# A change to a kernel

A Trainium2 kernel in raw Bass. Each change is traced through the code before it is run; then its result is given, and at the end why.

## The inputs

From the reference program:

~~~python
kernel_name = 'mk_conv_preact_d1_conv_nchw2048_r2_a66e94'
_drawn_inputs = setup_inputs
def setup_inputs(seed: int=0):
    np.random.seed(seed)
    _w = jnp.asarray
    def _rec_inputs():
        import jax
        import jax.numpy as jnp
        _gk = jax.random.key(seed)
        x = -9.26e-05 + 0.9999 * jax.random.normal(jax.random.fold_in(_gk, 1), (4, 1024, 48, 48), jnp.float32)
        return x
    x = _rec_inputs()
    def _L0_conv_setup():
        import jax, jax.numpy as jnp
        import numpy as np
        N, C, H, WD = (4, 1024, 48, 48)
        KH = 9
        key = jax.random.key(seed)
        k1, k2, k3 = jax.random.split(key, 3)
        fea = jax.random.normal(k1, (N, C, H, WD), dtype=jnp.float32)
        W = jax.random.normal(k2, (C, C, KH, 1), dtype=jnp.float32) * 0.01
        b = jax.random.normal(k3, (C,), dtype=jnp.float32) * 0.01
        return {'fea': fea, 'W': W, 'b': b}
    _L0_conv_all = _L0_conv_setup()
    _L0_conv_in = {k: v for k, v in _L0_conv_all.items() if k in ('W', 'b')}
    del _L0_conv_all
    return {'x': x, 'L0_conv_W': _L0_conv_in['W'], 'L0_conv_b': _L0_conv_in['b']}
def setup_inputs(seed=0):
    import zlib
    import numpy as np
    out = dict(_drawn_inputs(seed))
    spreads = {}
    factors = {'L0_conv_b': 8.0}
    for name, (base, spread) in spreads.items():
        noise = np.random.default_rng([zlib.crc32(name.encode()), seed]).standard_normal(out[name].shape)
        drawn = base * np.exp(spread * noise) if base else spread * noise
        out[name] = jnp.asarray(drawn.astype(out[name].dtype))
    for name, factor in factors.items():
        out[name] = (out[name] * factor).astype(out[name].dtype)
    return out
~~~

## The kernel

This version passes the check below. Lines that stand in the diff are not repeated here, as marked.

~~~python
from contextlib import ExitStack
import numpy as np
import concourse.bass as bass
from concourse import mybir
from concourse.alu_op_type import AluOpType as ALU
F32 = mybir.dt.float32
# ... lines 7 to 32 stand in the diff
        def sem(name):
# ... lines 34 to 45 stand in the diff
        delta = sb("delta", [P, K * NI])
        spread = sb("spread", [P, K * NI])
        gn_mean = sb("gn_mean", [P, K * NI])
        gn_var = sb("gn_var", [P, K * NI])
        gn_root = sb("gn_root", [P, K * NI])
        gn_std = sb("gn_std", [P, K * NI])
# ... lines 52 to 71 stand in the diff
        stats_done = sem("stats_done")
        const_ready = sem("const_ready")
        bn_step = sem("bn_step")
        moments_ready = sem("moments_ready")
        mean_summed = sem("mean_summed")
        spread_ready = sem("spread_ready")
# ... lines 78 to 95 stand in the diff
        def _(sp):
# ... lines 97 to 223 stand in the diff
            dve.wait_ge(bn_step, 1)
            for q in range(0, P, GN_GROUP):
                dve.memset(group_avg[q:q + GN_GROUP, q:q + GN_GROUP], 1.0 / GN_GROUP)
# ... lines 227 to 234 stand in the diff
                    channel_stats((d_ring, x_ring)[g % 2], g, range(c * TC, (c + 1) * TC)).then_inc(stats_done, 1)
# ... lines 236 to 243 stand in the diff
                if k >= 1:
                    channel_moments(k - 1)
# ... lines 246 to 261 stand in the diff
            dve.scalar_tensor_tensor(out=delta[:, :], in0=spread[:, :], scalar=-0.5, in1=gn_var[:, :],
                                     op0=ALU.mult, op1=ALU.mult).then_inc(bn_step, 1)
# ... lines 264 to 390 stand in the diff
    ins = [nc.dram_tensor(name, a.shape, F32, kind="ExternalInput").ap() for name, a in arrays.items()]
    down_rows = nc.dram_tensor("down_rows", x_rows.shape, F32, kind="Internal").ap()
# ... lines 393 to 396 stand in the diff
~~~

## The check

Each version is built for the chip and then run in the instruction-level simulator with its race detector on. The run must end, and the outputs must be finite and agree with the reference within bounds. A version can fail by a data race, a semaphore race, a deadlock, NaN or inf, wrong values, a read of memory that it has not written, or a refusal by the build. The simulator fills memory that was never written with NaN and refuses most reads of bytes that still belong to an earlier tile. The race detector takes semaphore waits and drains, with what follows from them, as order. Queue order serves between TensorE's matmuls and transposes, except in the row-tile case below; on another engine it does not order a compute instruction's write after an earlier compute instruction's read, whatever the distance. It also counts as data races, when nothing orders them, two engines on one PSUM bank and 32-partition quadrant, reads included; two matmuls from different row tiles of one tiling mode into one bank and quadrant; and two Pool instructions in which different Q7 cores both read or both write the same 16 partitions, the cores being counted from each operand's start partition. A wait on an engine's compute instruction covers its earlier compute instructions. Most reads of SBUF or PSUM bytes last written under another tensor's name are refused, padding included.

## Change 1, to the kernel above

~~~diff
--- before.py
+++ after.py
@@ -7,26 +7,51 @@
 F32R = mybir.dt.float32r
 ACT = mybir.ActivationFunctionType
 P = 128
-SLOTS = 8
+K = 8
+KB = 4
+C = 1024
+H = 48
+NI = 4
+WIDTH = 48
+COLS = NI * WIDTH
+CHUNKS = 3
+W16 = WIDTH // CHUNKS
+Q = 64
+HALF = 512
+B32 = 32
+QUADS = 4
 GN_GROUP = 32
 GN_EPS = 1e-5
+BN_DIM = 6
+RING = 8
+GROUPS = H // RING
+LAST = GROUPS - 1
 STAT_CHUNKS = 4
-DVE_LO = 3
-WAVE = 5
-BN_DIM = 6
+TC = K // STAT_CHUNKS
+ROWS = H - 1
+STEPS = CHUNKS * ROWS * 2
+DOWN = CHUNKS * ROWS
+JOBS = STEPS + 1
+XN_SLOTS = 4
+ACT_QUADS = 2
+BANKS = 8
+W_TILES = 16
+W_POOL = 13
+XN_AHEAD = 2
+SLOT_AT = ((0, 0), (0, 1), (P, 1), (P, 0))
+PAIR_AT = ((0, 2), (0, 1), (1, 2), (P, 1))
+def row_of(i):
+    step = i // CHUNKS
+    return step + 1 if step < ROWS else 2 * ROWS - 1 - step
+def blocks_of(j):
+    return ((j + 1) % 2, j % 2)
+def first_done(i):
+    return 2 * i + 1
+def second_done(i):
+    return 2 * i + 2
+def members(j):
+    return [i for i in (j - 1, j) if 0 <= i < STEPS]
 def build(nc, x_rows, w_t, bias, down_rows, out_rows):
-    H, _, row_elems = x_rows.shape
-    K = w_t.shape[0]
-    C = w_t.shape[2]
-    NI = 4
-    COLS = row_elems // K
-    WIDTH = COLS // NI
-    GROUPS = H // SLOTS
-    STEPS = 2 * (H - 1)
-    TC = K // STAT_CHUNKS
-    LAST = GROUPS - 1
-    assert GROUPS % 2 == 0 and K == SLOTS
-    assert H % SLOTS == 0 and STEPS % 2 == 0 and C == K * P and 2 * COLS <= 512
     with ExitStack() as ctx:
         def sb(name, shape, dt=F32):
             return ctx.enter_context(nc.sbuf_tensor(name, shape, dt))
@@ -34,12 +59,12 @@
             return ctx.enter_context(nc.semaphore(name))
         w_hi = sb("w_hi", [P, K, C], F32R)
         w_lo = sb("w_lo", [P, K, C], F32R)
-        carry = sb("carry", [P, 2, K, 2, COLS], F32R)
-        xn = sb("xn", [P, 2, K * COLS])
-        x_ring = sb("x_ring", [P, SLOTS, K * COLS])
-        d_ring = sb("d_ring", [P, SLOTS, K * COLS])
-        work = sb("work", [P, K * COLS])
-        summed = sb("summed", [P, 2, COLS])
+        st_hi = sb("st_hi", [P, K, 2 * P], F32R)
+        st_lo = sb("st_lo", [P, K, 2 * P], F32R)
+        x_ring = sb("x_ring", [P, RING, K * COLS])
+        d_ring = sb("d_ring", [P, RING, K * COLS])
+        xn = sb("xn", [P, XN_SLOTS, K * Q])
+        turn = sb("turn", [P, max(2 * HALF, K * NI * GROUPS * BN_DIM)])
         bias_sb = sb("bias_sb", [P, K])
         group_avg = sb("group_avg", [P, P])
         moments = sb("moments", [P, K * NI, 2])
@@ -52,20 +77,59 @@
         gn_rstd = sb("gn_rstd", [P, K * NI])
         eps = sb("eps", [P, 1])
         table_probe = sb("table_probe", [P, 1])
-        bank = [ctx.enter_context(nc.psum_tensor(f"bank{m}", [P, 512], F32)) for m in range(K)]
-        bn = work[:, 0:K * NI * GROUPS * BN_DIM].rearrange("p (c s) -> p c s", c=K * NI)
-        act_part = work[:, :].rearrange("p (m c) -> p m c", m=K)
-        def tile(ring, slot, k):
-            return ring[:, slot, k * COLS:(k + 1) * COLS]
-        w_raw = [d_ring[:, k + 1, 0:C] for k in range(K - 1)] + [xn[:, 0, 0:C]]
+        bank = [ctx.enter_context(nc.psum_tensor(f"bank{b}", [P, HALF], F32)) for b in range(BANKS)]
+        blocks = turn[:, 0:ACT_QUADS * P]
+        channels = turn[:, HALF:2 * HALF].rearrange("p (k c) -> p k c", k=KB)
+        bn = turn[:, 0:K * NI * GROUPS * BN_DIM].rearrange("p (c s) -> p c s", c=K * NI)
+        raw_area = d_ring[:, 1:RING, :].rearrange("p r e -> p (r e)")
+        w_raw = [raw_area[:, t * HALF:(t + 1) * HALF] for t in range(W_TILES)]
+        def w_place(t):
+            o, n = divmod(t, K)
+            return o, KB * blocks_of(o)[n // KB] + n % KB
+        def w_order(o, k):
+            b = blocks_of(o).index(k // KB)
+            return K * o + KB * b + k % KB
+        def w_cols(w, o, k):
+            return w[:, k, o * HALF:(o + 1) * HALF]
+        def stat_cols(ring, i):
+            return ring[:, :, i * WIDTH:(i + 1) * WIDTH]
+        def x_chunk(h, c, k0=0, k1=K):
+            row = x_ring[:, h % RING, :].rearrange("p (k n w) -> p k n w", k=K, n=NI)
+            return row[:, k0:k1, :, c * W16:(c + 1) * W16]
+        def d_chunk(h, c, k0=0, k1=K):
+            row = d_ring[:, h % RING, :].rearrange("p (k c e) -> p k c e", k=K, c=CHUNKS)
+            return row[:, k0:k1, c, :]
+        def xn_chunk(i, k0=0, k1=K):
+            return xn[:, i % XN_SLOTS, :].rearrange("p (k e) -> p k e", k=K)[:, k0:k1, :]
         def by_image(ap):
-            return ap.rearrange("p (n w) -> p n w", w=WIDTH)
-        def spread_over_width(table, k):
-            return table[:, k * NI:(k + 1) * NI].unsqueeze(2).broadcast_to([P, NI, WIDTH])
+            return ap.rearrange("p k (n w) -> p k n w", n=NI)
+        def table(t, k0=0, k1=K):
+            v = t[:, :].rearrange("p (k n) -> p k n", k=K)[:, k0:k1, :]
+            return v.unsqueeze(3).broadcast_to([P, k1 - k0, NI, W16])
+        def slot(st, i, k0, k1):
+            base, parity = SLOT_AT[i % 4]
+            return st[:, k0:k1, base:base + P].rearrange("p k (c s) -> p k c s", s=2)[:, :, :, parity]
+        def stationary(st, j, k):
+            if len(members(j)) == 1:
+                return slot(st, members(j)[0], k, k + 1).rearrange("p k c -> p (k c)")
+            base, step = PAIR_AT[j % 4]
+            return st[:, k, base:base + P] if step == 1 else st[:, k, base:base + 2 * P - base:2]
+        def source(t, q, u):
+            return t[q * B32:(q + 1) * B32, u * P:(u + 1) * P].rearrange("p (k a) -> p k a", k=KB)
+        def target(q, u):
+            return channels[u * B32:(u + 1) * B32, :, q * B32:(q + 1) * B32]
+        def used(j):
+            return Q * len(members(j))
+        def product_of(j, i):
+            if j % 2 == 0:
+                half = members(j).index(i)
+                return channels[:, :, half * Q:(half + 1) * Q]
+            parity = SLOT_AT[i % 4][1]
+            return channels.rearrange("p k (c s) -> p k c s", s=2)[:, :, :, parity]
         stat_loaded = [[sem(f"stat_loaded{a}_{c}") for c in range(STAT_CHUNKS)] for a in range(2)]
         last_loaded = [sem(f"last_loaded{k}") for k in range(K)]
         bias_loaded = sem("bias_loaded")
-        w_loaded = [sem(f"w_loaded{k}") for k in range(K)]
+        w_loaded = [sem(f"w_loaded{t}") for t in range(W_TILES)]
         w_hi_ready = sem("w_hi_ready")
         w_lo_ready = sem("w_lo_ready")
         w_lo_rest_ready = sem("w_lo_rest_ready")
@@ -78,18 +142,24 @@
         var_summed = sem("var_summed")
         std_ready = sem("std_ready")
         gn_ready = sem("gn_ready")
-        x_loaded = [sem(f"x_loaded{j}") for j in range(SLOTS)]
-        d_loaded = [sem(f"d_loaded{j}") for j in range(SLOTS)]
-        d_stored = [sem(f"d_stored{j}") for j in range(SLOTS)]
-        out_stored = [sem(f"out_stored{j}") for j in range(SLOTS)]
+        first_centred = sem("first_centred")
+        first_row = sem("first_row")
+        first_hi = sem("first_hi")
+        first_lo = sem("first_lo")
+        x_loaded = [sem(f"x_loaded{j}") for j in range(RING)]
+        d_loaded = [sem(f"d_loaded{j}") for j in range(RING)]
+        d_stored = [sem(f"d_stored{j}") for j in range(RING)]
+        out_stored = [sem(f"out_stored{j}") for j in range(RING)]
         centred = sem("centred")
         xn_ready = sem("xn_ready")
-        psum_ready = sem("psum_ready")
-        act_ready = sem("act_ready")
-        sum_ready = sem("sum_ready")
-        row_ready = sem("row_ready")
+        acc_ready = sem("acc_ready")
+        blocks_ready = sem("blocks_ready")
+        blocks_moved = sem("blocks_moved")
+        direct_done = sem("direct_done")
+        rectified = sem("rectified")
+        y_ready = sem("y_ready")
         hi_ready = sem("hi_ready")
-        carry_ready = sem("carry_ready")
+        lo_ready = sem("lo_ready")
         out_ready = sem("out_ready")
         block = ctx.enter_context(nc.Block())
         @block.sync
@@ -97,127 +167,139 @@
             for g in range(LAST):
                 area = g % 2
                 ring = (d_ring, x_ring)[area]
-                h0 = H - SLOTS * (g + 1)
+                h0 = H - RING * (g + 1)
                 for c in range(STAT_CHUNKS):
                     if g >= 2:
                         sp.wait_ge(stats_done, (g - 2) * STAT_CHUNKS + c + 1)
                     cols = slice(c * TC * COLS, (c + 1) * TC * COLS)
                     sp.dma_start(ring[:, :, cols],
-                                 x_rows[h0:h0 + SLOTS, :, cols].rearrange("h p e -> p h e")
+                                 x_rows[h0:h0 + RING, :, cols].rearrange("h p e -> p h e")
                                  ).then_inc(stat_loaded[area][c], 16)
             for k in range(K):
                 if k % TC == 0:
                     sp.wait_ge(stats_done, (LAST - 2) * STAT_CHUNKS + k // TC + 1)
                 cols = slice(k * COLS, (k + 1) * COLS)
-                sp.dma_start(x_ring[:, :, cols], x_rows[0:SLOTS, :, cols].rearrange("h p e -> p h e")
+                sp.dma_start(x_ring[:, :, cols], x_rows[0:RING, :, cols].rearrange("h p e -> p h e")
                              ).then_inc(last_loaded[k], 16)
             sp.wait_ge(stats_done, LAST * STAT_CHUNKS)
-            for k in range(K):
-                sp.dma_start(w_raw[k], w_t[k]).then_inc(w_loaded[k], 16)
-            def down_row(g, j):
-                h = SLOTS * g + j
-                sp.wait_ge(xn_ready, K * h)
-                sp.dma_start(x_ring[:, j, :], x_rows[bass.ds(h + SLOTS, 1), :, :].rearrange("o p e -> p (o e)")
-                             ).then_inc(x_loaded[j], 16)
-                sp.wait_ge(row_ready, K * h + K)
-                sp.dma_start(down_rows[bass.ds(h, 1), :, :].rearrange("o p e -> p (o e)"), d_ring[:, j, :]
-                             ).then_inc(d_stored[j], 16)
-            sp.wait_ge(row_ready, K)
-            with sp.Fori(0, GROUPS - 1) as g:
-                for j in range(SLOTS):
-                    down_row(g, j)
-            def up_row(back, j, load_x, load_d):
-                done = SLOTS * back + SLOTS - j
-                h = (back * -SLOTS) + (H - SLOTS + j)
-                sp.wait_ge(out_ready, K * done)
-                sp.dma_start(out_rows[bass.ds(h, 1), :, :].rearrange("o p e -> p (o e)"), x_ring[:, j, :]
-                             ).then_inc(out_stored[j], 16)
-                if load_d:
-                    sp.wait_ge(d_stored[j], 16 * (GROUPS - 1))
-                    sp.dma_start(d_ring[:, j, :],
-                                 down_rows[bass.ds(h - SLOTS, 1), :, :].rearrange("o p e -> p (o e)")
-                                 ).then_inc(d_loaded[j], 16)
-                if load_x:
-                    above = (j + 1) % SLOTS
-                    stored = back + 1 if j < SLOTS - 1 else back
-                    sp.wait_ge(out_stored[above], 16 * stored)
-                    sp.dma_start(x_ring[:, above, :],
-                                 x_rows[bass.ds(h + 1 - SLOTS, 1), :, :].rearrange("o p e -> p (o e)")
-                                 ).then_inc(x_loaded[above], 16)
-            for j in reversed(range(SLOTS)):
-                up_row(0, j, j < SLOTS - 1, True)
-            with sp.Fori(1, GROUPS - 1) as back:
-                for j in reversed(range(SLOTS)):
-                    up_row(back, j, True, True)
-            for j in reversed(range(1, SLOTS)):
-                up_row(GROUPS - 1, j, j == SLOTS - 1, False)
-            for k in range(K):
-                sp.wait_ge(out_ready, K * (H - 1) + k + 1)
-                sp.dma_start(out_rows[0, :, k * COLS:(k + 1) * COLS], tile(x_ring, 0, k)).then_inc(out_stored[0], 16)
-            sp.wait_ge(out_stored[0], 16 * (GROUPS - 1 + K))
-            for j in range(1, SLOTS):
-                sp.wait_ge(out_stored[j], 16 * GROUPS)
+            for t in range(W_TILES):
+                o, k = w_place(t)
+                sp.dma_start(w_raw[t], w_t[k, :, o * HALF:(o + 1) * HALF]
+                             ).then_inc(w_loaded[t], 16)
+            sp.wait_ge(first_row, 4)
+            sp.dma_start(down_rows[0, :, :], d_ring[:, 0, :]).then_inc(d_stored[0], 16)
+            sp.dma_start(x_ring[:, 0, :], x_rows[RING, :, :]).then_inc(x_loaded[0], 16)
+            for h in range(1, H - RING):
+                sp.wait_ge(y_ready, second_done(CHUNKS * h - 1))
+                sp.dma_start(down_rows[h, :, :], d_ring[:, h % RING, :]).then_inc(d_stored[h % RING], 16)
+                sp.dma_start(x_ring[:, h % RING, :], x_rows[h + RING, :, :]).then_inc(x_loaded[h % RING], 16)
+            for h in reversed(range(H)):
+                sp.wait_ge(out_ready, CHUNKS * (H - h))
+                sp.dma_start(out_rows[h, :, :], x_ring[:, h % RING, :]).then_inc(out_stored[h % RING], 16)
+                if h >= RING:
+                    sp.wait_ge(d_stored[h % RING], 16 * LAST)
+                    sp.dma_start(d_ring[:, h % RING, :], down_rows[h - RING, :, :]).then_inc(d_loaded[h % RING], 16)
+                above = h + 1
+                if RING <= above < H:
+                    sp.wait_ge(out_stored[above % RING], 16 * ((H - 1 - above) // RING + 1))
+                    sp.dma_start(x_ring[:, above % RING, :], x_rows[above - RING, :, :]
+                                 ).then_inc(x_loaded[above % RING], 16)
+            for r in range(RING):
+                sp.wait_ge(out_stored[r], 16 * GROUPS)
         @block.gpsimd
         def _(pool):
-            for k in range(K - DVE_LO):
-                pool.wait_ge(w_hi_ready, k + 1)
-                pool.tensor_tensor(w_lo[:, k, :], w_raw[k], w_hi[:, k, :].bitcast(F32),
+            for t in range(W_POOL):
+                o, k = w_place(t)
+                pool.wait_ge(w_hi_ready, t + 1)
+                pool.tensor_tensor(w_cols(w_lo, o, k), w_raw[t], w_cols(w_hi, o, k).bitcast(F32),
                                    ALU.subtract).then_inc(w_lo_ready, 1)
             pool.wait_ge(gn_ready, 1)
-            def normalise(g, j, reloaded, reused):
-                h = SLOTS * g + j
-                if reloaded:
-                    pool.wait_ge(x_loaded[j], 16 * g)
-                for k in range(K):
-                    if reused:
-                        pool.wait_ge(row_ready, K * (h - 2) + k + 1)
-                    dst = by_image(tile(xn, j % 2, k))
-                    pool.tensor_tensor(dst, by_image(tile(x_ring, j, k)), spread_over_width(gn_mean, k),
-                                       ALU.subtract).then_inc(centred, 1)
-                    pool.wait_ge(centred, K * (h - 1) + k + 1)
-                    pool.tensor_tensor(dst, dst, spread_over_width(gn_rstd, k), ALU.mult).then_inc(xn_ready, 1)
-            for j in range(1, SLOTS):
-                if j == 2:
-                    pool.wait_ge(w_lo_rest_ready, DVE_LO)
-                normalise(0, j, False, j > 2)
-            with pool.Fori(1, GROUPS) as g:
-                for j in range(SLOTS):
-                    normalise(g, j, True, True)
-            def output(back, j, loaded, made=carry_ready):
-                done = SLOTS * back + SLOTS - j
-                if loaded:
-                    pool.wait_ge(x_loaded[j], 16 * (GROUPS - 1 + back))
-                for k in range(K):
-                    pool.wait_ge(made, K * (H - 2 + done) + k + 1)
-                    pool.tensor_tensor(tile(x_ring, j, k), tile(x_ring, j, k), tile(d_ring, j, k),
-                                       ALU.add).then_inc(out_ready, 1)
-            for j in reversed(range(SLOTS)):
-                output(0, j, False)
-            with pool.Fori(1, GROUPS - 1) as back:
-                for j in reversed(range(SLOTS)):
-                    output(back, j, True)
-            for j in reversed(range(1, SLOTS)):
-                output(GROUPS - 1, j, True)
-            output(GROUPS - 1, 0, True, row_ready)
+            def normalise(i):
+                h, c = row_of(i), i % CHUNKS
+                if h >= RING:
+                    pool.wait_ge(x_loaded[h % RING], 16 * (h // RING))
+                if i >= XN_SLOTS:
+                    pool.wait_ge(y_ready, second_done(i - XN_SLOTS))
+                dst = by_image(xn_chunk(i))
+                pool.tensor_tensor(dst, x_chunk(h, c), table(gn_mean), ALU.subtract).then_inc(centred, 1)
+                pool.wait_ge(centred, i + 1)
+                pool.tensor_tensor(dst, dst, table(gn_rstd), ALU.mult).then_inc(xn_ready, 1)
+            def output(i):
+                h, c = row_of(i), i % CHUNKS
+                if h < H - RING:
+                    pool.wait_ge(x_loaded[h % RING], 16 * (LAST + (H - 1 - h) // RING))
+                if i >= STEPS - CHUNKS:
+                    pool.wait_ge(y_ready, second_done(i))
+                pool.tensor_tensor(x_chunk(h, c), x_chunk(h, c), by_image(d_chunk(h, c)), ALU.add).then_inc(out_ready, 1)
+            def split_lo(j, i):
+                b = j % 2
+                pool.wait_ge(hi_ready, first_done(i) if i == j else second_done(i))
+                pool.tensor_tensor(slot(st_lo, i + CHUNKS, b * KB, (b + 1) * KB),
+                                  d_chunk(row_of(i), i % CHUNKS, b * KB, (b + 1) * KB),
+                                  slot(st_hi, i + CHUNKS, b * KB, (b + 1) * KB).bitcast(F32),
+                                  ALU.subtract).then_inc(lo_ready, 1)
+            for i in range(XN_AHEAD):
+                normalise(i)
+            for j in range(JOBS):
+                for i in members(j):
+                    if i < STEPS - CHUNKS:
+                        split_lo(j, i)
+                if j + XN_AHEAD < DOWN:
+                    normalise(j + XN_AHEAD)
+                if DOWN - CHUNKS <= j - 1:
+                    output(j - 1)
         @block.scalar
         def _(act):
             act.dma_start(bias_sb[:, :], bias).then_inc(bias_loaded, 16)
+            def w_round(t):
+                o, k = w_place(t)
+                act.wait_ge(w_loaded[t], 16)
+                act.activation(w_cols(w_hi, o, k), w_raw[t], ACT.Copy).then_inc(w_hi_ready, 1)
+            def first_split(n, c, k0, k1):
+                act.wait_ge(first_row, n + 1)
+                act.activation(slot(st_hi, c, k0, k1), d_chunk(0, c, k0, k1), ACT.Copy).then_inc(first_hi, 1)
             act.wait_ge(const_ready, 1)
             act.activation(table_probe[:, :], eps[:, 0:1], ACT.Sqrt)
-            for k in range(2):
-                act.wait_ge(w_loaded[k], 16)
-                act.activation(w_hi[:, k, :], w_raw[k], ACT.Copy).then_inc(w_hi_ready, 1)
+            for t in range(3):
+                w_round(t)
             act.wait_ge(var_summed, 1)
-            act.activation(gn_std[:, :], bank[1][:, 0:K * NI], ACT.Sqrt, bias=eps[:, 0:1]).then_inc(std_ready, 1)
-            for k in range(2, K):
-                act.wait_ge(w_loaded[k], 16)
-                act.activation(w_hi[:, k, :], w_raw[k], ACT.Copy).then_inc(w_hi_ready, 1)
+            act.activation(gn_std[:, :], bank[7][:, 0:K * NI], ACT.Sqrt, bias=eps[:, 0:1]).then_inc(std_ready, 1)
+            for t in range(3, K):
+                w_round(t)
+            first_split(0, 0, KB, K)
+            first_split(1, 0, 0, KB)
+            for t in range(K, K + 3):
+                w_round(t)
+            first_split(2, 1, 0, K)
+            for t in range(K + 3, W_TILES):
+                w_round(t)
+            first_split(3, 2, 0, K)
             act.wait_ge(bias_loaded, 16)
-            with act.Fori(0, STEPS) as s:
-                for m in range(K):
-                    act.wait_ge(psum_ready, K * s + m + 1)
-                    act.activation(act_part[:, m, :], bank[m][:, COLS:2 * COLS], ACT.Identity,
-                                   bias=bias_sb[:, m:m + 1]).then_inc(act_ready, 1)
+            def move_blocks(j):
+                act.wait_ge(blocks_ready, j + 1)
+                for u in range(ACT_QUADS):
+                    for q in range(used(j) // B32):
+                        final = act.activation(target(q, u), source(blocks, q, u), ACT.Copy)
+                final.then_inc(blocks_moved, 1)
+            def rectify(j):
+                act.wait_ge(blocks_moved, j + 1)
+                act.wait_ge(direct_done, j + 1)
+                for kk in range(KB):
+                    k = (j % 2) * KB + kk
+                    cols = channels[:, kk, 0:used(j)]
+                    final = act.activation(cols, cols, ACT.Relu, bias=bias_sb[:, k:k + 1])
+                final.then_inc(rectified, 1)
+            def split_hi(j, i):
+                b = j % 2
+                act.wait_ge(y_ready, first_done(i) if i == j else second_done(i))
+                act.activation(slot(st_hi, i + CHUNKS, b * KB, (b + 1) * KB),
+                               d_chunk(row_of(i), i % CHUNKS, b * KB, (b + 1) * KB), ACT.Copy).then_inc(hi_ready, 1)
+            for j in range(JOBS):
+                move_blocks(j)
+                rectify(j)
+                for i in members(j):
+                    if i < STEPS - CHUNKS:
+                        split_hi(j, i)
         @block.vector
         def _(dve):
             dve.memset(group_avg[:, :], 0.0).then_inc(bn_step, 1)
@@ -227,8 +309,8 @@
             dve.memset(eps[:, :], GN_EPS).then_inc(const_ready, 1)
             def channel_stats(ring, g, tiles):
                 for i in range(tiles.start * NI, tiles.stop * NI):
-                    last = dve.bn_stats(bn[:, i, g * BN_DIM:(g + 1) * BN_DIM], ring[:, :, i * WIDTH:(i + 1) * WIDTH])
-                return last
+                    final = dve.bn_stats(bn[:, i, g * BN_DIM:(g + 1) * BN_DIM], stat_cols(ring, i))
+                return final
             for g in range(LAST):
                 for c in range(STAT_CHUNKS):
                     dve.wait_ge(stat_loaded[g % 2][c], 16 * (g // 2 + 1))
@@ -236,8 +318,8 @@
             def channel_moments(k):
                 dve.wait_ge(stats_done, LAST * STAT_CHUNKS + k + 1)
                 for i in range(k * NI, (k + 1) * NI):
-                    last = dve.bn_aggr(moments[:, i, :], bn[:, i, :])
-                last.then_inc(moments_ready, 1)
+                    final = dve.bn_aggr(moments[:, i, :], bn[:, i, :])
+                final.then_inc(moments_ready, 1)
             for k in range(K):
                 dve.wait_ge(last_loaded[k], 16)
                 channel_stats(x_ring, LAST, range(k, k + 1)).then_inc(stats_done, 1)
@@ -246,16 +328,16 @@
             channel_moments(K - 1)
             dve.wait_ge(mean_summed, 1)
             dve.wait_ge(moments_ready, K)
-            dve.tensor_tensor(delta[:, :], moments[:, :, 0], bank[0][:, 0:K * NI], ALU.subtract).then_inc(bn_step, 1)
+            dve.tensor_tensor(delta[:, :], moments[:, :, 0], bank[6][:, 0:K * NI], ALU.subtract).then_inc(bn_step, 1)
             dve.wait_ge(bn_step, 2)
             dve.tensor_tensor(spread[:, :], delta[:, :], delta[:, :], ALU.mult).then_inc(bn_step, 1)
             dve.wait_ge(bn_step, 3)
             dve.tensor_tensor(spread[:, :], spread[:, :], moments[:, :, 1], ALU.add).then_inc(spread_ready, 1)
-            dve.tensor_copy(gn_mean[:, :], bank[0][:, 0:K * NI]).then_inc(bn_step, 1)
+            dve.tensor_copy(gn_mean[:, :], bank[6][:, 0:K * NI]).then_inc(bn_step, 1)
             dve.wait_ge(var_summed, 1)
             dve.wait_ge(std_ready, 1)
             dve.reciprocal(gn_root[:, :], gn_std[:, :]).then_inc(bn_step, 1)
-            dve.tensor_scalar(gn_var[:, :], bank[1][:, 0:K * NI], GN_EPS, None, ALU.add).then_inc(bn_step, 1)
+            dve.tensor_scalar(gn_var[:, :], bank[7][:, 0:K * NI], GN_EPS, None, ALU.add).then_inc(bn_step, 1)
             dve.wait_ge(bn_step, 5)
             dve.tensor_tensor(spread[:, :], gn_root[:, :], gn_root[:, :], ALU.mult).then_inc(bn_step, 1)
             dve.wait_ge(bn_step, 7)
@@ -264,127 +346,111 @@
             dve.wait_ge(bn_step, 8)
             dve.scalar_tensor_tensor(out=gn_rstd[:, :], in0=delta[:, :], scalar=1.5, in1=gn_root[:, :],
                                      op0=ALU.add, op1=ALU.mult).then_inc(gn_ready, 1)
-            def split(row, parity, j, m):
-                dve.wait_ge(row_ready, K * row + m + 1)
-                dve.tensor_copy(carry[:, parity, m, 0, :], tile(d_ring, j, m)).then_inc(hi_ready, 1)
-                dve.wait_ge(hi_ready, K * row + m + 1)
-                dve.tensor_tensor(carry[:, parity, m, 1, :], tile(d_ring, j, m),
-                                  carry[:, parity, m, 0, :].bitcast(F32), ALU.subtract).then_inc(carry_ready, 1)
+            def first_normalise(n, c, k0, k1):
+                dst = by_image(d_chunk(0, c, k0, k1))
+                dve.tensor_tensor(dst, x_chunk(0, c, k0, k1), table(gn_mean, k0, k1), ALU.subtract
+                                  ).then_inc(first_centred, 1)
+                dve.wait_ge(first_centred, n + 1)
+                dve.tensor_tensor(dst, dst, table(gn_rstd, k0, k1), ALU.mult).then_inc(first_row, 1)
+            def first_split(n, c, k0, k1):
+                dve.wait_ge(first_hi, n + 1)
+                dve.tensor_tensor(slot(st_lo, c, k0, k1), d_chunk(0, c, k0, k1),
+                                  slot(st_hi, c, k0, k1).bitcast(F32), ALU.subtract).then_inc(first_lo, 1)
             dve.wait_ge(gn_ready, 1)
-            for m in range(K):
-                for i in range(m * NI, (m + 1) * NI):
-                    cols = slice(i * WIDTH, (i + 1) * WIDTH)
-                    last = dve.tensor_scalar(d_ring[:, 0, cols], x_ring[:, 0, cols], gn_mean[:, i:i + 1],
-                                             gn_rstd[:, i:i + 1], ALU.subtract, ALU.mult)
-                last.then_inc(row_ready, 1)
-                split(0, 0, 0, m)
-            for k in range(K - DVE_LO, K):
-                dve.wait_ge(w_hi_ready, k + 1)
-                dve.tensor_tensor(w_lo[:, k, :], w_raw[k], w_hi[:, k, :].bitcast(F32),
+            first_normalise(0, 0, KB, K)
+            first_normalise(1, 0, 0, KB)
+            first_split(0, 0, KB, K)
+            first_split(1, 0, 0, KB)
+            first_normalise(2, 1, 0, K)
+            first_normalise(3, 2, 0, K)
+            first_split(2, 1, 0, K)
+            for t in range(W_POOL, W_TILES):
+                o, k = w_place(t)
+                dve.wait_ge(w_hi_ready, t + 1)
+                dve.tensor_tensor(w_cols(w_lo, o, k), w_raw[t], w_cols(w_hi, o, k).bitcast(F32),
                                   ALU.subtract).then_inc(w_lo_rest_ready, 1)
-            def tile_of(ring, slot):
-                return lambda m: tile(ring, slot, m)
-            def row_tiles(row, j, parity, addend, xn_before=None, last=False):
-                for m in range(K):
-                    n = K * (row - 1) + m
-                    dve.wait_ge(act_ready, n + 1)
-                    dve.tensor_tensor(summed[:, m % 2, :], bank[m][:, 0:COLS], act_part[:, m, :],
-                                      ALU.add).then_inc(sum_ready, 1)
-                    dve.wait_ge(sum_ready, n + 1)
-                    if xn_before is not None:
-                        dve.wait_ge(xn_ready, xn_before + m + 1)
-                    dve.scalar_tensor_tensor(out=tile(d_ring, j, m), in0=summed[:, m % 2, :], scalar=0.0,
-                                             in1=addend(m), op0=ALU.max, op1=ALU.add).then_inc(row_ready, 1)
-                    if not last:
-                        split(row, parity, j, m)
-            def down_row(g, j, reused):
-                h = SLOTS * g + j
-                if reused:
-                    dve.wait_ge(d_stored[j], 16 * g)
-                row_tiles(h, j, j % 2, tile_of(xn, j % 2), K * (h - 1))
-            for j in range(1, SLOTS):
-                down_row(0, j, False)
-            with dve.Fori(1, GROUPS) as g:
-                for j in range(SLOTS):
-                    down_row(g, j, True)
-            def up_row(back, j, loaded, last=False):
-                row = H - 1 + SLOTS * back + SLOTS - 1 - j
-                if loaded:
-                    dve.wait_ge(d_loaded[j], 16 * back)
-                row_tiles(row, j, j % 2, tile_of(d_ring, j), last=last)
-            for j in reversed(range(SLOTS - 1)):
-                up_row(0, j, False)
-            with dve.Fori(1, GROUPS - 1) as back:
-                for j in reversed(range(SLOTS)):
-                    up_row(back, j, True)
-            for j in reversed(range(1, SLOTS)):
-                up_row(GROUPS - 1, j, True)
-            up_row(GROUPS - 1, 0, True, last=True)
+            first_split(3, 2, 0, K)
+            def turn_blocks(j):
+                dve.wait_ge(acc_ready, j + 1)
+                dve.transpose(blocks[0:used(j), :], bank[j % BANKS][0:used(j), 0:ACT_QUADS * P]).then_inc(blocks_ready, 1)
+                for u in range(ACT_QUADS, QUADS):
+                    for q in range(used(j) // B32):
+                        final = dve.transpose(target(q, u), source(bank[j % BANKS], q, u))
+                final.then_inc(direct_done, 1)
+            def make_half(j, i):
+                h, c, b = row_of(i), i % CHUNKS, j % 2
+                here = d_chunk(h, c, b * KB, (b + 1) * KB)
+                if i < DOWN:
+                    dve.wait_ge(xn_ready, i + 1)
+                    if h >= RING:
+                        dve.wait_ge(d_stored[h % RING], 16 * (h // RING))
+                    addend = xn_chunk(i, b * KB, (b + 1) * KB)
+                else:
+                    if h < H - RING:
+                        dve.wait_ge(d_loaded[h % RING], 16 * ((H - 1 - h) // RING))
+                    addend = here
+                dve.tensor_tensor(here, product_of(j, i), addend, ALU.add).then_inc(y_ready, 1)
+            for j in range(JOBS):
+                turn_blocks(j)
+                dve.wait_ge(rectified, j + 1)
+                for i in members(j):
+                    make_half(j, i)
         @block.tensor
         def _(pe):
             pe.wait_ge(const_ready, 1)
             pe.wait_ge(moments_ready, K)
-            pe.matmul(bank[0][:, 0:K * NI], group_avg[:, :], moments[:, :, 0],
+            pe.matmul(bank[6][:, 0:K * NI], group_avg[:, :], moments[:, :, 0],
                       start=True, stop=True).then_inc(mean_summed, 1)
             pe.wait_ge(spread_ready, 1)
-            pe.matmul(bank[1][:, 0:K * NI], group_avg[:, :], spread[:, :],
+            pe.matmul(bank[7][:, 0:K * NI], group_avg[:, :], spread[:, :],
                       start=True, stop=True).then_inc(var_summed, 1)
-            def product(parity, m, k):
-                out_cols = slice(m * P, (m + 1) * P)
-                pe.matmul(bank[m][:, 0:2 * COLS], w_hi[:, k, out_cols],
-                          carry[:, parity, k, :, :].rearrange("p s c -> p (s c)"), start=(k == 0), stop=False)
-                last = pe.matmul(bank[m][:, 0:COLS], w_lo[:, k, out_cols], carry[:, parity, k, 0, :],
-                                 start=False, stop=(k == K - 1))
-                if k == K - 1:
-                    last.then_inc(psum_ready, 1)
-            for k in range(K - DVE_LO):
-                pe.wait_ge(w_lo_ready, k + 1)
-                pe.wait_ge(carry_ready, k + 1)
-                for m in range(K):
-                    product(0, m, k)
-            pe.wait_ge(w_lo_rest_ready, DVE_LO)
-            pe.wait_ge(carry_ready, K)
-            for m in range(K):
-                for k in range(K - DVE_LO, K):
-                    product(0, m, k)
-            for t in range(WAVE):
-                pe.wait_ge(carry_ready, K + t + 1)
-                for m in range(t):
-                    product(1, m, t)
-                for k in range(t + 1):
-                    product(1, t, k)
-            pe.wait_ge(carry_ready, 2 * K)
-            for m in range(WAVE):
-                for k in range(WAVE, K):
-                    product(1, m, k)
-            for m in range(WAVE, K):
-                for k in range(K):
-                    product(1, m, k)
-            with pe.Fori(1, STEPS // 2) as pair:
-                for parity in range(2):
-                    done = K * (2 * pair + parity)
-                    pe.wait_ge(carry_ready, done + K - 2)
-                    for k in range(K - 2):
-                        product(parity, 0, k)
-                    pe.wait_ge(carry_ready, done + K - 1)
-                    product(parity, 0, K - 2)
-                    for k in range(K - 1):
-                        product(parity, 1, k)
-                    pe.wait_ge(carry_ready, done + K)
-                    product(parity, 0, K - 1)
-                    product(parity, 1, K - 1)
-                    for m in range(2, K):
-                        for k in range(K):
-                            product(parity, m, k)
+            def wait_w(ready, rest, o, k):
+                t = w_order(o, k)
+                if rest is None or t < W_POOL:
+                    pe.wait_ge(ready, t + 1)
+                else:
+                    pe.wait_ge(rest, t - W_POOL + 1)
+            def wait_split(ready, first, j, n):
+                if j == 0 and n in (0, KB):
+                    pe.wait_ge(first, 1 + n // KB)
+                elif j in (1, 2) and n == 0:
+                    pe.wait_ge(first, 2 + j)
+                elif j >= CHUNKS and j < STEPS:
+                    if n == 0:
+                        pe.wait_ge(ready, first_done(j - CHUNKS))
+                    elif n == KB:
+                        pe.wait_ge(ready, second_done(j - CHUNKS))
+            for j in range(JOBS):
+                o = j % 2
+                out = bank[j % BANKS][0:used(j), :]
+                if j >= BANKS:
+                    pe.wait_ge(direct_done, j - BANKS + 1)
+                for n in range(K):
+                    k = KB * blocks_of(j)[n // KB] + n % KB
+                    final = n == K - 1
+                    wait_split(hi_ready, first_hi, j, n)
+                    if j < 2:
+                        wait_w(w_hi_ready, None, o, k)
+                    pe.matmul(out, stationary(st_hi, j, k), w_cols(w_hi, o, k), start=(n == 0), stop=False)
+                    if j < 2:
+                        wait_w(w_lo_ready, w_lo_rest_ready, o, k)
+                    pe.matmul(out, stationary(st_hi, j, k), w_cols(w_lo, o, k), start=False, stop=False)
+                    wait_split(lo_ready, first_lo, j, n)
+                    last = pe.matmul(out, stationary(st_lo, j, k), w_cols(w_hi, o, k), start=False, stop=final)
+                    if final:
+                        last.then_inc(acc_ready, 1)
 def kernel(x, L0_conv_W, L0_conv_b):
     import concourse.bacc as bacc
     from concourse.bass_utils import run_bass_kernel_spmd
     x, w, b = np.asarray(x), np.asarray(L0_conv_W), np.asarray(L0_conv_b)
-    N, C, H, W = x.shape
-    K = C // P
+    N, C_, H_, W = x.shape
     tap = (w.shape[2] - 1) // 2
-    x_rows = np.ascontiguousarray(x.reshape(N, K, P, H, W).transpose(3, 2, 1, 0, 4)).reshape(H, P, K * N * W)
-    w_t = np.ascontiguousarray(w[:, :, tap, 0].T).reshape(K, P, C)
+    def by_quadrant(a):
+        lead = a.shape[:-1]
+        split = a.reshape(lead + (2, KB, QUADS, B32))
+        return np.ascontiguousarray(np.swapaxes(split, -3, -2)).reshape(lead + (C_,))
+    x_rows = np.ascontiguousarray(x.reshape(N, K, P, H_, W).transpose(3, 2, 1, 0, 4)).reshape(H_, P, K * N * W)
+    w_t = by_quadrant(w[:, :, tap, 0].T).reshape(K, P, C_)
     bias = np.ascontiguousarray(b.reshape(K, P).T)
     nc = bacc.Bacc("TRN2", target_bir_lowering=False, num_devices=1)
     arrays = {"x_rows": x_rows, "w_t": w_t, "bias": bias}
@@ -393,4 +459,4 @@
     out_rows = nc.dram_tensor("out_rows", x_rows.shape, F32, kind="ExternalOutput").ap()
     build(nc, *ins, down_rows, out_rows)
     got = run_bass_kernel_spmd(nc, [arrays], core_ids=[0]).results[0]["out_rows"]
-    return np.ascontiguousarray(got.reshape(H, P, K, N, W).transpose(3, 2, 1, 0, 4)).reshape(N, C, H, W)
+    return np.ascontiguousarray(got.reshape(H_, P, K, N, W).transpose(3, 2, 1, 0, 4)).reshape(N, C_, H_, W)
~~~

### Trace

1. The hunks in order.
- Constants and helpers: `K = 8`, `COLS = 192`, `Q = 64`, and the tables `SLOT_AT`, `PAIR_AT`, `members`.
- Buffers: `carry`, `work` and `summed` go. `st_hi`, `st_lo` and `turn` arrive, `turn` being viewed as `blocks`, `channels` and `bn`. `w_raw` lies in slots 1 to 6 of `d_ring`.
- Semaphores: `acc_ready`, `blocks_ready`, `blocks_moved`, `direct_done`, `rectified`, `y_ready`, `lo_ready` and the `first_*` group.
- SP: Python loops over rows.
- Pool: three jobs (`normalise`, `output`, `split_lo`) plus 13 weight tiles.
- ACT: weight rounding, `move_blocks`, `rectify`, `split_hi`.
- DVE: statistics now use banks 6 and 7; then `turn_blocks` and `make_half`.
- PE: the data is stationary, the weights move, and `bank[j % 8]` accumulates.
- Host: the weight columns are permuted by quadrant.

2. Space and the weight area. Per partition, in KiB: 32+32+8+8+48+48+8+4.5, about 189 with the large tables, plus roughly 2 for small ones. That is well below the usable 208. `w_raw` needs 16*512 = 8192 of the 10752 elements in slots 1 to 7. Can row 1 overwrite a raw tile still being read? Job 0 waits for tiles 0 to 7, which cover elements 0 to 4095, so slots 1 and 2 are free. Slot 3 is first written at step 6, after job 1 has waited for all 16 tiles, the last three through `w_lo_rest_ready`. This closes.

3. Weight order. For tile 0, `w_place` gives o=0, k=4; tiles 0..7 give k=4..7,0..3. `w_order(0, 4)` returns 0 and `w_order(1, 5)` returns 13, the first `rest` tile, waited as 1. These agree.

4. Counts of `y_ready`. Job 0 makes step 0 (1). Job 1 makes step 0 (2) and step 1 (3). Job 2 makes step 1 (4) and step 2 (5). So `first_done(i)=2i+1` and `second_done(i)=2i+2` match, and `split_hi` and `split_lo` follow the same order. Job 3 waits `first_done(0)` at n=0 and `second_done(0)` at n=4, both reached by job 1. A middle job, 100, waits 195 and 196, which jobs 97 and 98 reach. The last, job 282, has one member and needs no new split.

5. Deadlock. Pool runs `normalise(j + 2)`, waiting `second_done(j - 2)`, made in job j-1. DVE in job j needs xn count j+1, already issued two jobs earlier. SP reloads slot 0 after `first_row` 4, and row h after `second_done(3h-1)`; row 8 then finds `x_loaded[0]` at 16. Rows 0..39 give five stores per slot, matching `16 * LAST`. No cycle appears.

6. PSUM. Job j uses bank j%8 and, from j=8, waits `direct_done` j-7, whose DVE increment also covers the earlier transpose into `blocks`. ACT reads only SBUF here. Banks 6 and 7 were read by DVE and ACT before `first_row` and `first_hi`, which PE awaits in job 0. No conflict.

7. Transposed layout. The Trainium skill says the Vector engine transposes independent 32x32 blocks. Column `u*128 + k*32 + c` is channel `k*128 + u*32 + c` of the half after `by_quadrant`. `target(q, u)` puts it at partition `u*32 + c`, tile k, columns `q*32` onward. So PSUM row r becomes column r of `channels`.

8. Which step owns which PSUM row? In job 2, `PAIR_AT[2] = (1, 2)` takes columns 1,3,...,255: first slot 1 (step 1), then slot 2 (step 2). `members(2).index` agrees. In job 4, `PAIR_AT[0] = (0, 2)` takes columns 0,2,...,254. Columns 0..126 are `SLOT_AT[0]`, step 4; columns 128..254 are `SLOT_AT[3]`, step 3. Yet `half = members(j).index(i)` over [3, 4] gives step 3 the first half. Steps 3 and 4 swap products, and so in every j%4==0 with two members. Nothing restores the order. The values are wrong from row 2 on.

9. Reuse of `turn`. Is every overwrite ordered after its last reader?
- `bn` is read by `bn_aggr`; DVE waits `moments_ready` K before going on.
- `blocks` is read by ACT; DVE rewrites it after `rectified` j+1, which covers ACT's earlier copies.
- ACT's `move_blocks(j+1)` writes the lower 64 partitions of `channels` after `blocks_ready` j+2, incremented by a DVE instruction behind `make_half(j)`. That is covered.
- DVE's own direct transposes remain. `make_half(0, 0)` reads `channels[:, :, 0:64]` on all 128 partitions. Next on DVE come `wait_ge(acc_ready, 2)`, the transpose into `blocks`, and `dve.transpose(target(q, u), ...)` for u=2,3, writing partitions 64..127 of the same columns.

10. Does `acc_ready` 2 follow `make_half(0, 0)`? PE job 1 waits `first_hi` 3, `first_lo` 3 and the weights, none downstream of `y_ready` 1. For a middle job, `acc_ready` j+2 follows `lo_ready` `second_done(j-2)`, a product of job j-1, not of `make_half(j)`. The `blocks_ready` increment lies behind the read, but only ACT waits on it; DVE waits neither on that nor on `y_ready`. The removed code had `sum_ready` and `row_ready` waits on DVE that covered reuse of `summed`; these went with it. Under the stated check, DVE queue order does not order a write after an earlier read. This is an unordered pair, present in every job from 1 on.

11. Other reuse. `st_hi` slot i+3 formerly held step i-1, last read by job i; `split_hi(i, i)` follows `y_ready`, hence `acc_ready` of job i. `st_lo` goes through `hi_ready` and inherits that. `xn` slots wait `second_done(i - 4)`. `rectify` runs in place after both `blocks_moved` and `direct_done`. These hold.

12. Weighing. Two faults stand: the DVE overwrite of `channels` behind its own read, met in job 1, and the swapped halves in jobs 4, 8 and so on, seen only at the final comparison. The first is met earlier and would be reported by the race detector; the second would give wrong values if the race were not counted. The forecast is a data race, with wrong values as the alternative.

Verdict before the run: it fails with a data race (chance of passing: 3 in 100).

### Result

The version failed with a data race.

~~~text
RaceCondition: Single-core race (core 0)
WRITE(turn) without proper synchronization with prior op READ(turn) which is DVE instruction #260, but this WRITE is only synchronized with DVE instructions through #259.
Prior Instruction I-8312 : DVE TensorTensor wait:S[xn_ready]>=1 out=[dt.float32@d_ring_set+1536:[[12288, 128], [192, 4], [1, 64]]] in=[dt.float32@turn_set+512:[[1152, 128], [128, 4], [1, 64]], dt.float32@xn_set:[[2048, 128], [1, 256]]] op=AluOpType.add  update:S[y_ready]++1
Current Instruction I-8315 : DVE StreamTranspose out=[dt.float32@turn_set+74240:[[1152, 32], [128, 4], [1, 32]]] in=[dt.float32@bank1_set+256:[[512, 32], [1, 128]]] 
~~~

## Trying a fix

Steps 9 and 10 found it: `make_half(0, 0)` is DVE #260, the reader of `turn`; `bank1`'s direct transpose, covered only through #259, overwrites it. DVE must await `y_ready` 2j-1. Step 8's swapped halves also need `half` taken from `SLOT_AT`, matching the stationary order.

~~~diff
--- before.py
+++ after.py
@@ -123,5 +123,5 @@
         def product_of(j, i):
             if j % 2 == 0:
-                half = members(j).index(i)
+                half = SLOT_AT[i % 4][0] // P
                 return channels[:, :, half * Q:(half + 1) * Q]
             parity = SLOT_AT[i % 4][1]
@@ -373,4 +373,6 @@
             def turn_blocks(j):
                 dve.wait_ge(acc_ready, j + 1)
+                if j >= 1:
+                    dve.wait_ge(y_ready, 2 * j - 1)
                 dve.transpose(blocks[0:used(j), :], bank[j % BANKS][0:used(j), 0:ACT_QUADS * P]).then_inc(blocks_ready, 1)
                 for u in range(ACT_QUADS, QUADS):
~~~

After job j-1 `y_ready` stands at 2j-1, so the wait covers every earlier read of `channels` and cannot deadlock; job 282 waits for 563. `SLOT_AT` gives step 4 the first half and step 3 the second in job 4, keeps jobs with j%4==2, and gives 0 for the lone steps 0 and 281. The remaining risk is an unseen fault in later jobs, which the first race hid; the traced counts make that less likely. Chance of passing: 85 in 100.

The patched version passed the check.

The run confirms both hunks together; neither was tested alone, and the patched version was not run on a chip. The wait supplies the missing order and the `half` line cures the swapped products. The "must" of the cause is too strong: a DVE drain there would also serve. Standing before the transpose into `blocks`, the wait orders that one too, which it did not need; just before the direct transposes it would still order every DVE write to `channels`.

## Why change 1 failed

The check decides the first fault: outside TensorE, queue order does not order a compute instruction's write after an earlier compute instruction's read. Before the change, `split` waited on `row_ready` between the reads of `summed` and its reuse. The second fault's rule is that the product's half must follow the stationary columns, that is the base in `SLOT_AT`, not the order of `members(j)`.

The chip is likely unharmed by the race (not run). In the Trainium skill's Vector engine page, a model holds an instruction whose output starts in another quadrant than the last SBUF output until every earlier Vector instruction has finished. The transpose into `blocks` starts in quadrant 0 and the next direct one in quadrant 2. The swapped halves would be wrong there too.

The trace in hindsight. The forecast was right: steps 9 and 10 decided it, and they hold. Step 8 holds as well by recount. The failing run stopped before any comparison, so the swapped halves were never run alone; the patched version takes `half` from `SLOT_AT[i % 4][0] // P` and passed. The trace did not ask whether the chip would hold the transpose.

To carry over. When a buffer is read and then rewritten on one engine's queue, other than TensorE's, look for a wait or a drain between the two that orders the write after the last read. A wait on another engine's progress counts only if that progress itself follows the read.
